# A change to a kernel

A Trainium2 kernel in Tile for eight cores. Each change is traced through the code before it is run; then its result is given, and at the end why.

## The inputs

From the reference program:

~~~python
kernel_name = 'mk_conv_attn_hybrid_d2_conv_nhwc96_b0d37e'
~~~

The reference program's inputs, by name, type and shape, before any split over the cores:

~~~text
x: bfloat16 [4, 64, 64, 96]
L0_conv_ln_gamma: bfloat16 [96]
L0_conv_ln_beta: bfloat16 [96]
L0_conv_W_in: bfloat16 [96, 4896]
L0_conv_b_in: bfloat16 [4896]
L0_conv_W_out: bfloat16 [96, 96]
L0_conv_b_out: bfloat16 [96]
L1_attn_Wqkv: bfloat16 [96, 288]
L1_attn_bqkv: bfloat16 [288]
L1_attn_Wff: bfloat16 [96, 96]
L1_attn_bff: bfloat16 [96]
L1_ffn_W1: bfloat16 [384, 96]
L1_ffn_b1: bfloat16 [384]
L1_ffn_W2: bfloat16 [96, 384]
L1_ffn_b2: bfloat16 [96]
~~~

## The kernel

This version passes the check below.

~~~python
import numpy as np
import ml_dtypes
import concourse.bass as bass
from concourse import mybir
from concourse.libnrt import get_dma_mask_from_physical, logical_to_physical_core_id
from concourse.libnrt import PhysicalAddress
BF = mybir.dt.bfloat16
F32 = mybir.dt.float32
F16 = mybir.dt.float16
U16 = mybir.dt.uint16
AL = mybir.AluOpType
AF = mybir.ActivationFunctionType
ET = mybir.EngineType
LNEXP = "natural_log_exp_and_others"
NU = 24
PLAN = ((0, 2, 0, 0, 128), (2, 4, 1, 0, 128), (4, 6, 2, 0, 128), (6, 7, 3, 0, 64), (7, 8, 3, 64, 64))
ONE_BF2 = float(np.array([1, 1], ml_dtypes.bfloat16).view(np.float32)[0])
ONE_HF2 = float(np.array([1, 1], np.float16).view(np.float32)[0])
C = 96
H = 48
T = 4096
CH = 512
NCH = T // CH
NG = 4
GRP = 512
MAGIC = float(3 * 2 ** 30)
def input_shard_spec():
    return {"x": (("core_a", "core_b"), None, None, None)}
def _tables():
    bf = np.zeros((128, 128 + 144 + 96 + 96 + 64 + 96 + 64 * 12), np.float32)
    off = {}
    pos = 0
    def put(name, arr):
        nonlocal pos
        off[name] = (pos, arr.shape[0], arr.shape[1])
        bf[: arr.shape[0], pos:pos + arr.shape[1]] = arr
        pos += arr.shape[1]
    put("ident", np.eye(128, dtype=np.float32))
    ind = np.zeros((128, 144), np.float32)
    for cg in range(3):
        for p in range(128):
            ind[p, cg * 48 + cg * 16 + p // 8] = 1.0
    put("ind", ind)
    j = -1.0 / 96.0
    jhi = float(np.float32(j).astype(ml_dtypes.bfloat16))
    put("jhi", np.full((96, 96), jhi, np.float32))
    put("jlo", np.full((96, 96), j - jhi, np.float32))
    oh = np.zeros((96, 64), np.float32)
    for k in range(8):
        oh[:, k * 8 + k] = 1.0
    put("oh", oh)
    hm = np.zeros((96, 96), np.float32)
    for h in range(6):
        hm[h * 16:(h + 1) * 16, h * 16:(h + 1) * 16] = 16.0
    put("hm", hm)
    sel = np.zeros((8, 8 * 96), np.float32)
    for k in range(8):
        sel[k, k * 96:(k + 1) * 96] = 1.0
    put("sel", sel)
    f = np.zeros((96, 288), np.float32)
    f[:, 0:96] = np.eye(96) - 1.0 / 96.0
    for c in range(96):
        g = c // 3
        f[g * 3:(g + 1) * 3, 96 + c] = 1.0 / 3.0
    f[:, 192:288] = np.eye(96)
    return bf.astype(ml_dtypes.bfloat16), off, f
def kernel(tc, ins, outs):
    nc = tc.nc
    out = outs[0]
    x = ins["x"]
    tab, off, ftab = _tables()
    tab_d = nc.inline_tensor(tab, name="tab_bf")
    ftab_d = nc.inline_tensor(ftab, name="tab_f32")
    one_d = (nc.inline_tensor(np.ones((1, T), ml_dtypes.bfloat16), name="one_bf"),
             nc.inline_tensor(np.ones((1, T), np.float16), name="one_hf"))
    W_in, b_in = ins["L0_conv_W_in"], ins["L0_conv_b_in"]
    with (
        tc.sbuf_pool(name="const", bufs=1) as cp,
        tc.sbuf_pool(name="work", bufs=2) as wp,
    ):
        yo = cp.tile([H, NG * GRP], BF, name="yo")
        s1o = cp.tile([C, C], BF, name="s1o")
        gath = cp.tile([128, 8, NG, 384], BF, name="gath")
        with tc.collective(
            replica_groups=[list(range(8))],
            shared_outs=[yo[:], s1o[:], gath[:]],
            sems=6 + NG,
        ) as cc, tc.manual_schedule():
            body(nc, tc, cc, ins, out, x, tab, off, tab_d, ftab_d, one_d, W_in, b_in,
                 cp, wp, yo, s1o, gath)
def peer(arm, rank):
    logical = arm.logical - arm.logical % 8 + rank
    phys = logical_to_physical_core_id(logical, arm.node_id_4)
    pa = PhysicalAddress.from_phys(phys, node_id=arm.node_id_4)
    return pa, get_dma_mask_from_physical(arm.pa.phys, phys)
def body(nc, tc, cc, ins, out, x, tab, off, tab_d, ftab_d, one_d, W_in, b_in,
         cp, wp, yo, s1o, gath):
    nc.scalar.preload_act_table_set(LNEXP)
    ones = cp.tile([128, 512], BF, name="ones")
    nc.vector.memset(ones[:].bitcast(F32), ONE_BF2)
    tabs = cp.tile([128, tab.shape[1]], BF, name="tabs")
    nc.sync.dma_start(out=tabs[:, 0:128], in_=tab_d[:, 0:128])
    xt = cp.tile([128, 8, 4, C], BF, name="xt")
    xv = x.rearrange("b h w c -> (b h w) c").rearrange("(m p j) c -> p m j c", p=128, j=4)
    for i, eng in enumerate((nc.scalar, nc.sync, nc.scalar, nc.sync)):
        eng.dma_start(out=xt[:, 2 * i:2 * i + 2], in_=xv[:, 2 * i:2 * i + 2])
    nc.scalar.dma_start(out=tabs[:, 128:], in_=tab_d[:, 128:])
    ftabs = cp.tile([C, 288], F32, name="ftabs")
    nc.gpsimd.dma_start(out=ftabs[:], in_=ftab_d[:, :])
    def K(name):
        o, r, n = off[name]
        return tabs[0:r, o:o + n]
    ident = K("ident")
    i96 = ident[0:C, 0:C]
    hb_sp = nc.sync.partition_id() % 2
    hb_pe = nc.tensor.partition_id() % 2
    NW = 3 * H + 3 * 768
    W = cp.tile([128, NW], BF, name="W")
    nc.vector.memset(W[C:128, :].bitcast(F32), 0.0)
    b_in2 = b_in.rearrange("(o n) -> o n", o=1)
    big_in = W_in[:, 3 * C:].rearrange("c (k n) -> c k n", k=3)
    big_b = b_in2[:, 3 * C:].rearrange("c (k n) -> c k n", k=3)
    for base, dst in ((2 * C, 0), (0, H)):
        nc.sync.dma_start(out=W[0:C, dst:dst + H], in_=W_in[:, bass.ds(hb_sp * H + base, H)])
        nc.sync.dma_start(out=W[C:C + 1, dst:dst + H], in_=b_in2[:, bass.ds(hb_sp * H + base, H)])
    Wv = W[:, 3 * H:].rearrange("c (k n) -> c k n", k=3)
    nc.sync.dma_start(out=Wv[0:C], in_=big_in[:, :, bass.ds(hb_sp * 768, 768)])
    nc.sync.dma_start(out=Wv[C:C + 1], in_=big_b[:, :, bass.ds(hb_sp * 768, 768)])
    nc.sync.dma_start(out=W[0:C, 2 * H:3 * H], in_=W_in[:, bass.ds(hb_sp * H + C, H)])
    nc.sync.dma_start(out=W[C:C + 1, 2 * H:3 * H], in_=b_in2[:, bass.ds(hb_sp * H + C, H)])
    AO, BO, CO = 3 * H, 3 * H + 768, 3 * H + 1536
    xT = cp.tile([128, T], BF, name="xT")
    xn = cp.tile([128, T], F16, name="xn")
    nc.vector.memset(xT[C:128, :].bitcast(F32), ONE_BF2)
    ua = cp.tile([128, NG * GRP], BF, name="ua")
    gam8 = cp.tile([8, C], BF, name="gam8")
    nc.gpsimd.dma_start(out=gam8[:], in_=ins["L0_conv_ln_gamma"].rearrange("(o n) -> o n", o=1).to_broadcast([8, C]))
    betab = cp.tile([C, 1], BF, name="betab")
    nc.gpsimd.dma_start(out=betab[:], in_=ins["L0_conv_ln_beta"].rearrange("(n o) -> n o", o=1))
    w1 = cp.tile([128, 3, C], BF, name="w1")
    nc.gpsimd.dma_start(out=w1[:], in_=ins["L1_ffn_W1"].rearrange("(b p) c -> p b c", p=128))
    w2 = cp.tile([C, 384], BF, name="w2")
    nc.gpsimd.dma_start(out=w2[:], in_=ins["L1_ffn_W2"][:, :])
    b1 = cp.tile([128, 3, 1], BF, name="b1")
    nc.gpsimd.dma_start(out=b1[:], in_=ins["L1_ffn_b1"].rearrange("(b p o) -> p b o", p=128, o=1))
    b2 = cp.tile([128, C], BF, name="b2")
    nc.gpsimd.dma_start(out=b2[:], in_=ins["L1_ffn_b2"].rearrange("(o n) -> o n", o=1).to_broadcast([128, C]))
    Ib = cp.tile([128, C], BF, name="Ib")
    nc.vector.memset(Ib[C:128, :], 0.0)
    nc.gpsimd.dma_start(out=Ib[0:C, :], in_=tab_d[0:C, 0:C])
    nc.gpsimd.dma_start(out=Ib[C:C + 1, :], in_=ins["L0_conv_b_out"].rearrange("(o n) -> o n", o=1))
    Wqkv = cp.tile([128, 288], BF, name="Wqkv")
    nc.vector.memset(Wqkv[C:128, :], 0.0)
    nc.gpsimd.dma_start(out=Wqkv[0:C, :], in_=ins["L1_attn_Wqkv"][:, :])
    nc.gpsimd.dma_start(out=Wqkv[C:C + 1, :], in_=ins["L1_attn_bqkv"].rearrange("(o n) -> o n", o=1))
    Wff = cp.tile([C, C], BF, name="Wff")
    nc.gpsimd.dma_start(out=Wff[:], in_=ins["L1_attn_Wff"][:, :])
    bff = cp.tile([1, C], BF, name="bff")
    nc.gpsimd.dma_start(out=bff[:], in_=ins["L1_attn_bff"].rearrange("(o n) -> o n", o=1))
    nc.gpsimd.memset(xn[C:128, :].bitcast(F32), ONE_HF2)
    nc.gpsimd.memset(ua[C:128, :].bitcast(F32), ONE_BF2)
    Wo = cp.tile([H, 2, C], BF, name="Wo")
    nc.sync.dma_start(out=Wo[:, 0, :], in_=ins["L0_conv_W_out"][bass.ds(hb_sp * H, H), :])
    nc.sync.dma_start(out=Wo[:, 1, :], in_=ins["L0_conv_W_out"][bass.ds(H - hb_sp * H, H), :])
    eps = cp.tile([128, 2], F32, name="eps")
    nc.vector.memset(eps[:, 0:1], 1e-5)
    nc.vector.memset(eps[:, 1:2], 1e-3)
    du = cp.tile([C, T + 1], F16, name="du")
    nc.vector.memset(du[:, 0:1], 0.0)
    gd = cp.tile([H, T], F16, name="gd")
    ysb = [cp.tile([H, 2, 4 * p[4]], BF, name="ysb%d" % i) for i, p in enumerate(PLAN)]
    xo = cp.tile([128, NG * GRP], BF, name="xo")
    t_tok = cp.tile([128, NG, 4, C], F32, name="t_tok")
    u_tok = [cp.tile([PLAN[i][4], 4, C + 1], BF, name="u_tok%d" % i) for i in range(len(PLAN))]
    for u in u_tok:
        nc.gpsimd.memset(u[:, :, C:C + 1], 1.0)
    M = cp.tile([128, C], BF, name="M")
    nc.vector.memset(M[C:128, :], 0.0)
    W1T = cp.tile([C, 3, 128], F16, name="W1T")
    W2T = cp.tile([128, 3, C], F16, name="W2T")
    b1f = cp.tile([128, 3], F32, name="b1f")
    b2h = cp.tile([128, C], F16, name="b2h")
    WqT = cp.tile([C, C + 1], BF, name="WqT")
    s1 = cp.tile([C, C], BF, name="s1")
    n1 = cp.tile([C, C], BF, name="n1")
    e97 = cp.tile([1, C + 1], BF, name="e97")
    nc.vector.memset(e97[:], 0.0)
    nc.vector.memset(e97[:, C:C + 1], 1.0)
    def q_mul(ap16):
        u = ap16.bitcast(U16)
        nc.vector.tensor_scalar(u, u, MAGIC, MAGIC, AL.add, AL.subtract)
    def moments(src, n, name):
        bs = wp.tile([n, 4, 6], F32, name=name + "b")
        mv = wp.tile([n, 4, 2], F32, name=name + "m")
        for q in range(4):
            nc.vector.bn_stats(bs[:, q, :], src[:, q, :])
        for q in range(4):
            nc.vector.bn_aggr(mv[:, q, :], bs[:, q, :])
        return mv
    def rstd(mv, n, name):
        lv = wp.tile([n, 4], F32, name=name + "l")
        nc.scalar.activation(lv[:], mv[:, :, 1], AF.Ln, bias=eps[0:n, 0:1])
        r = wp.tile([n, 4], F32, name=name + "r")
        nc.scalar.activation(r[:], lv[:], AF.Exp, scale=-0.5)
        return r
    def center(dst, src, mv, r):
        for q in range(4):
            nc.vector.tensor_scalar(dst[:, q, :], src[:, q, :], mv[:, q, 0:1], r[:, q:q + 1], AL.subtract, AL.mult)
    idh = cp.tile([128, 128], F16, name="idh")
    nc.gpsimd.tensor_copy(idh[:], ident)
    Gs = cp.tile([C + 1, C + 1], F16, name="Gs")
    Hs = cp.tile([C + 1, C], BF, name="Hs")
    with (
        tc.psum_pool(name="psb", bufs=2) as psb,
        tc.psum_pool(name="psm", bufs=1) as psm,
    ):
        scan_phase(**{k: v for k, v in locals().items()})
    with tc.psum_pool(name="pst", bufs=1) as pst:
        tail_phase(**{k: v for k, v in locals().items() if k not in ("psb", "psm")})
def scan_phase(nc, tc, cc, ins, cp, wp, psb, psm, yo, s1o, xt, K, ident, i96, hb_pe, W, AO, BO, CO,
               gam8, betab, Wo, Ib, Wqkv, Wff, bff, w1, w2, b1, b2, eps, ones, xT, xn, ua, du, gd, ysb, xo, t_tok, u_tok,
               M, W1T, W2T, b1f, b2h, WqT, s1, n1, e97, q_mul, moments, rstd, center, Gs, Hs, ftabs, hb_sp, **_):
    def big(shape, dt, name):
        return psb.tile(shape, dt, name=name, tag="big")
    def misc(shape, name, dt=F32):
        return psm.tile(shape, dt, name=name, tag="misc", bufs=2)
    def warm(n):
        p = misc([128, CH], "warm")
        for _ in range(n):
            nc.tensor.matmul(p[:], ones[:, 0:128], ones[:], start=True, stop=True)
    warm(7)
    bst = cp.tile([C, 8, 6], F32, name="bst")
    for m in range(8):
        tp = big([C, 4, 128], BF, "tp") if m % 2 else misc([C, 4, 128], "tp", BF)
        for j in range(4):
            nc.tensor.transpose(tp[:, j, :], xt[:, m, j, :], ident)
        nc.vector.bn_stats(bst[:, m, :], tp[:].rearrange("c j p -> c (j p)"))
        nc.scalar.copy(xT[0:C, m * CH:(m + 1) * CH].rearrange("c (p j) -> c j p", j=4), tp[:])
    nc.sync.dma_start(out=xo[:].rearrange("c (k h w) -> c k h w", h=1, w=256),
                      in_=xT[:].rearrange("c (k h w) -> c k h w", h=2, w=256)[:, :, bass.ds(hb_sp, 1), :])
    st = cp.tile([C, 8], F32, name="st")
    nc.vector.bn_aggr(st[:, 0:2], bst[:].rearrange("c a b -> c (a b)"))
    nc.vector.scalar_tensor_tensor(st[:, 1:2], st[:, 0:1], st[:, 0:1], st[:, 1:2], AL.mult, AL.add)
    warm(3)
    gs = misc([C, 2], "gs")
    nc.tensor.matmul(gs[:], ftabs[:, 96:192], st[:, 0:2], start=True, stop=True)
    nc.vector.tensor_copy(st[:, 2:4], gs[:])
    nc.vector.scalar_tensor_tensor(st[:, 4:5], st[:, 2:3], st[:, 2:3], st[:, 3:4], AL.mult, AL.subtract)
    nc.scalar.activation(st[:, 5:6], st[:, 4:5], AF.Ln, bias=eps[0:C, 0:1], scale=-1.0)
    nc.scalar.activation(st[:, 6:7], st[:, 5:6], AF.Exp, scale=-0.5)
    W1 = cp.tile([128, C], F16, name="Wcen")
    nc.vector.memset(W1[C:128, :], 0.0)
    nc.vector.scalar_tensor_tensor(st[:, 7:8], st[:, 2:3], -1.0, st[:, 6:7], AL.mult, AL.mult)
    nc.vector.tensor_scalar(W1[0:C, :], ftabs[:, 0:96], st[:, 6:7], None, AL.mult)
    warm(7)
    po = misc([1, C], "po")
    nc.tensor.matmul(po[:], st[:, 7:8], ftabs[:, 0:96], start=True, stop=True)
    nc.vector.tensor_copy(W1[C:C + 1, :], po[:])
    selg = cp.tile([8, 8, C], F16, name="selg")
    nc.gpsimd.tensor_tensor(selg[:], K("sel").rearrange("p (a b) -> p a b", a=8),
                            gam8[:, None, :].to_broadcast([8, 8, C]), AL.mult)
    betaf = cp.tile([C, 1], F32, name="betaf")
    nc.gpsimd.tensor_copy(betaf[:], betab[:])
    oh = K("oh").rearrange("p (a b) -> p a b", a=8)
    vs = psm.tile([8, CH], F32, name="vs", tag="kv", bufs=1)
    sqs = []
    def square_sum(i):
        for j in range(2):
            m = 2 * i + j
            nc.tensor.matmul(vs[:], oh[:, m, :], sqs[i][:, j, :], start=(m == 0), stop=(m == 7))
    for i in range(4):
        zp = big([C, 2, CH], F32, "zp")
        for j in range(2):
            m = 2 * i + j
            nc.tensor.matmul(zp[:, j, :], W1[:], xT[:, m * CH:(m + 1) * CH], start=True, stop=True)
        sq = wp.tile([C, 2, CH], BF, name="sq")
        nc.scalar.activation(sq[:], zp[:], AF.Square)
        nc.vector.tensor_copy(xn[0:C, 2 * i * CH:2 * (i + 1) * CH].rearrange("c (a b) -> c a b", a=2), zp[:])
        sqs.append(sq)
        if i:
            square_sum(i - 1)
    warm(2)
    square_sum(3)
    warm(5)
    lv = wp.tile([8, CH], F32, name="lv", bufs=1)
    nc.scalar.activation(lv[:], vs[:], AF.Ln, bias=eps[0:8, 1:2], scale=1.0 / 96.0)
    rf = wp.tile([8, CH], F16, name="rf", bufs=1)
    nc.scalar.activation(rf[:], lv[:], AF.Exp, scale=-0.5)
    w1h = cp.tile([128, 3, C], F16, name="w1h")
    w1b = cp.tile([128, 3, C], BF, name="w1b")
    w2h = cp.tile([C, 384], F16, name="w2h")
    w2b = cp.tile([C, 384], BF, name="w2b")
    b1h = cp.tile([128, 3], F16, name="b1h")
    for h_, o_ in ((w1h[:], w1[:]), (w2h[:], w2[:]), (b1h[:], b1[:, :, 0]), (b2h[:], b2[:])):
        nc.vector.tensor_copy(h_, o_)
    for h_ in (w1h, w2h, b1h, b2h):
        q_mul(h_[:])
    nc.vector.tensor_copy(w1b[:], w1h[:])
    nc.vector.tensor_copy(w2b[:], w2h[:])
    nc.vector.tensor_copy(b1f[:], b1h[:])
    def weights(b):
        tp = misc([C, 128], "tw1", BF)
        nc.tensor.transpose(tp[:], w1b[:, b, :], ident)
        tp2 = misc([128, C], "tw2", BF)
        nc.tensor.transpose(tp2[:], w2b[:, b * 128:(b + 1) * 128], i96)
        yield
        nc.scalar.copy(W1T[:, b, :], tp[:])
        nc.scalar.copy(W2T[:, b, :], tp2[:])
    def wq():
        tq = misc([C, C + 1], "tq", BF)
        nc.tensor.transpose(tq[:], Wqkv[0:C + 1, 0:C], ident[0:C + 1, 0:C + 1])
        yield
        nc.scalar.copy(WqT[:], tq[:])
    def scale(m):
        sl = slice(m * CH, (m + 1) * CH)
        rb = misc([C, CH], "rb")
        nc.tensor.matmul(rb[:], selg[:, m, :], rf[:], start=True, stop=True)
        yield
        nc.vector.tensor_tensor(xn[0:C, sl], xn[0:C, sl], rb[:], AL.mult)
    def shift(m):
        yield
        sl = slice(m * CH, (m + 1) * CH)
        eng = nc.vector if m < 2 else nc.gpsimd
        eng.tensor_scalar(xn[0:C, sl], xn[0:C, sl], 1.0, betaf[:], AL.mult, AL.add)
    def delta(m):
        sl = slice(m * CH, (m + 1) * CH)
        dup = misc([C, CH], "dup")
        nc.tensor.matmul(dup[:], W[:, 0:C], xn[:, sl], start=True, stop=True)
        yield
        nc.scalar.copy(du[:, m * CH + 1:(m + 1) * CH + 1], dup[:])
    def gate(m):
        sl = slice(m * CH, (m + 1) * CH)
        gp = misc([H, CH], "gp")
        nc.tensor.matmul(gp[:], W[:, C:C + H], xn[:, sl], start=True, stop=True)
        yield
        gsb[m] = wp.tile([H, CH], F16, name="gsb")
        nc.scalar.activation(gsb[m][:], gp[:], AF.Sigmoid)
    def gate_mul(m):
        yield
        sl = slice(m * CH, (m + 1) * CH)
        nc.vector.tensor_tensor(gd[:, sl], gsb[m][:], du[0:H, m * CH + 1:(m + 1) * CH + 1], AL.mult)
    rows, gsb = {}, {}
    def spread(m):
        yield
        c0 = m * CH
        dbc = wp.tile([128, 3, CH], F16, name="dbc")
        ubc = wp.tile([128, 3, CH], F16, name="ubc")
        for cg in range(3):
            nc.sync.dma_start(out=dbc[:, cg, :],
                              in_=du[cg * 16:(cg + 1) * 16, c0:c0 + CH].rearrange("(a o) t -> a o t", o=1).to_broadcast([16, 8, CH]))
            nc.sync.dma_start(out=ubc[:, cg, :],
                              in_=du[H + cg * 16:H + (cg + 1) * 16, c0 + 1:c0 + 1 + CH].rearrange("(a o) t -> a o t", o=1).to_broadcast([16, 8, CH]))
        rows[m] = dbc, ubc
    ind = K("ind").rearrange("p (a b) -> p a b", a=3)
    a_s, b_s, c_s, ap_, bp_, g_, cg_, yp_ = ({} for _ in range(8))
    groups = ((AO, "pa", a_s, 3), (BO, "pb", b_s, 3), (CO, "pc", c_s, 4))
    def proj(k, which):
        m, cg = divmod(k, 3)
        c0 = m * CH
        for base, name, dst, bufs in groups[which]:
            p = big([128, 2, CH], F32, name)
            for sh in range(2):
                o = base + cg * 256 + sh
                nc.tensor.matmul(p[:, sh, :], W[:, o:o + 255:2], xn[:, c0:c0 + CH], start=True, stop=True)
            dst[k] = wp.tile([128, 2, CH], F16, name=name + "s", bufs=bufs)
            nc.scalar.copy(dst[k][:], p[:])
    def mul_a(k):
        m, cg = divmod(k, 3)
        ap_[k] = wp.tile([128, 2, CH], F16, name="ap_")
        nc.vector.tensor_tensor(ap_[k][:], a_s.pop(k)[:], rows[m][0][:, cg:cg + 1, :].to_broadcast([128, 2, CH]), AL.mult)
    def mul_b(k):
        m, cg = divmod(k, 3)
        bp_[k] = wp.tile([128, 2, CH], F16, name="bp_", bufs=3)
        nc.gpsimd.tensor_tensor(bp_[k][:], b_s.pop(k)[:], rows[m][1][:, cg:cg + 1, :].to_broadcast([128, 2, CH]), AL.mult)
    def scan(k, sh):
        if sh == 0:
            g_[k] = wp.tile([128, 2, CH], BF, name="g%d" % (k % 3))
        init = 0.0 if k < 3 else g_[k - 3][:, sh, CH - 1:CH]
        nc.vector.tensor_tensor_scan(g_[k][:, sh, :], ap_[k][:, sh, :], bp_[k][:, sh, :], init, AL.mult, AL.add)
    def mul_c(k):
        cg_[k] = wp.tile([128, 2, CH], BF, name="cgp", bufs=3)
        eng = nc.vector if k % 3 == 0 or k >= 22 else nc.gpsimd
        eng.tensor_tensor(cg_[k][:], c_s.pop(k)[:], g_[k][:], AL.mult)
    def total(k):
        m, cg = divmod(k, 3)
        if cg == 0:
            yp_[m] = psm.tile([H, CH], F32, name="yp", tag="y", bufs=1)
        for sh in range(2):
            nc.tensor.matmul(yp_[m][:], ind[:, cg, :], cg_[k][:, sh, :],
                             start=(cg == 0 and sh == 0), stop=(cg == 2 and sh == 1))
    def finish(m):
        c0 = m * CH
        i = next(i for i, p in enumerate(PLAN) if p[0] <= m < p[1])
        o = (m - PLAN[i][0]) * 256
        nc.vector.tensor_tensor(ysb[i][:, :, o:o + 256],
                                yp_[m][:].rearrange("c (h w) -> c h w", h=2),
                                gd[:, c0:c0 + CH].rearrange("c (h w) -> c h w", h=2), AL.mult)
    def send(i):
        yield
        k0, k1 = PLAN[i][0:2]
        for arm in tc.SwitchCoreId([ET.Pool], n=128):
            r = arm.logical % 8
            pa, mask = peer(arm, r ^ 1)
            cc.remote_dma(yo[:, k0 * 256:k1 * 256], ysb[i][:, 1 - r % 2, :], remote_sem=cc.sems[i],
                          pid=pa.pnc, routing_id=pa.rid, dma_engine_mask=mask)
    def arrive(i):
        yield
        k0, k1 = PLAN[i][0:2]
        cc.wait_inc(cc.sems[i], 16, acquire=[yo[:, k0 * 256:k1 * 256]])
    gram = [None]
    parts = {}
    def post_sum(i):
        k0, k1, grp, p0, n = PLAN[i]
        tp = parts[i, "tp"] = misc([n, 4, C], "tps")
        for q in range(4):
            c0, c1 = k0 * 256 + q, k1 * 256
            nc.tensor.matmul(tp[:, q, :], xo[:, c0:c1:4], Ib[:], start=True, stop=False)
            nc.tensor.matmul(tp[:, q, :], ysb[i][:, bass.ds(hb_pe, 1), q::4], Wo[:, 0, :], start=False, stop=False)
            nc.tensor.matmul(tp[:, q, :], yo[:, c0:c1:4], Wo[:, 1, :], start=False, stop=True)
        yield
        nc.scalar.copy(t_tok[p0:p0 + n, grp], tp[:])
        parts[i, "mv"] = moments(tp, n, "pu")
    def post_rstd(i):
        yield
        parts[i, "r"] = rstd(parts[i, "mv"], PLAN[i][4], "pu")
    def post_norm(i):
        yield
        center(u_tok[i][:, :, 0:C], parts[i, "tp"], parts[i, "mv"], parts[i, "r"])
    def post_gram(i):
        k0, k1, grp, p0, n = PLAN[i]
        if gram[0] is None:
            gram[0] = psm.tile([C + 1, C + 1], F32, name="gram", tag="kv", bufs=1)
        for q in range(4):
            nc.tensor.matmul(gram[0][:], u_tok[i][:, q, :], u_tok[i][:, q, :],
                             start=(i == 0 and q == 0), stop=(i == len(PLAN) - 1 and q == 3))
        ut = misc([C, 4, n], "ut", BF)
        for q in range(4):
            nc.tensor.transpose(ut[:, q, :], u_tok[i][:, q, 0:C], ident[0:n, 0:n])
        yield
        nc.scalar.copy(ua[0:C, grp * GRP:(grp + 1) * GRP].rearrange("c (q p) -> c q p", q=4)[:, :, p0:p0 + n], ut[:])
    jobs = {}
    def at(slot, fn, *args):
        jobs.setdefault(slot, []).append((fn, args))
    def table():
        yield
        nc.scalar.preload_act_table_set(LNEXP)
    for m in range(2, 8):
        at(m - 2, scale, m)
        at(m - 1, shift, m)
        at(m, delta, m)
        at(3 * m - 3, spread, m)
    for m in range(8):
        s = m if m < 2 else 7 + m // 2
        at(s, gate, m)
        at(s + 1, gate_mul, m)
    at(12, table)
    for b in range(3):
        at(14 + b, weights, b)
    at(17, wq)
    for i, s in enumerate((9, 14, 20, 23, 25)):
        for d, fn in enumerate((send, arrive, post_sum, post_rstd, post_norm, post_gram)):
            at(s + d, fn, i)
    def run(fn, *args):
        for _ in fn(*args):
            pass
    run(scale, 0)
    run(shift, 0)
    run(delta, 0)
    run(spread, 0)
    run(scale, 1)
    run(shift, 1)
    proj(0, slice(0, 3))
    run(delta, 1)
    run(spread, 1)
    proj(1, slice(0, 3))
    mul_b(0)
    mul_a(0)
    last = max(jobs)
    NEED = {"weights": 2}
    NEED.update(dict.fromkeys(("shift", "gate_mul", "spread", "send", "arrive", "post_rstd", "post_norm", "table"), 0))
    for k in range(last + 1):
        if k + 2 < NU:
            proj(k + 2, slice(0, 1))
        if 0 <= k - 2 < NU:
            total(k - 2)
        now = []
        for fn, args in jobs.get(k, ()):
            need = NEED.get(fn.__name__, 1)
            while now and sum(n for _, n in now) + need > 2:
                next(now.pop(0)[0], None)
            job = fn(*args)
            next(job, None)
            now.append((job, need))
        if k + 2 < NU:
            proj(k + 2, slice(1, 3))
        if k < NU:
            scan(k, 0)
        if k + 1 < NU:
            mul_b(k + 1)
            mul_a(k + 1)
        if k < NU:
            scan(k, 1)
        if 0 <= k - 1 < NU:
            mul_c(k - 1)
        if 0 <= k - 2 < NU and (k - 2) % 3 == 2:
            finish((k - 2) // 3)
        for job, _ in now:
            next(job, None)
    nc.scalar.mul(Gs[:], gram[0][:], 1.0 / 64.0)
    hp = misc([C + 1, C], "hp")
    nc.tensor.matmul(hp[:], Gs[:], Wqkv[0:C + 1, C:2 * C], start=True, stop=True)
    nc.scalar.copy(Hs[:], hp[:])
    sp = misc([C, C], "sp")
    nc.tensor.matmul(sp[:], Wqkv[0:C + 1, 2 * C:3 * C], Hs[:], start=True, stop=True)
    nc.vector.tensor_tensor(s1[:], sp[:], K("hm"), AL.mult)
    for arm in tc.SwitchCoreId([ET.Pool], n=128):
        pa, mask = peer(arm, (arm.logical % 8) ^ 1)
        cc.remote_dma(s1o[:], s1[:], remote_sem=cc.sems[5], pid=pa.pnc, routing_id=pa.rid, dma_engine_mask=mask)
    cc.wait_inc(cc.sems[5], 16, acquire=[s1o[:]])
    n1p = misc([C, C], "n1p")
    nc.tensor.matmul(n1p[:], s1[:], Wff[:], start=True, stop=False)
    nc.tensor.matmul(n1p[:], s1o[:], Wff[:], start=False, stop=True)
    nc.vector.tensor_copy(n1[:], n1p[:])
    mp = misc([C + 1, C], "mp")
    nc.tensor.matmul(mp[:], WqT[:], n1[:], start=True, stop=False)
    nc.tensor.matmul(mp[:], e97[:], bff[:], start=False, stop=True)
    nc.vector.tensor_copy(M[0:C + 1, :], mp[:])
def tail_phase(nc, tc, cc, out, cp, wp, pst, gath, t_tok, ua, M, W1T, W2T, b1f, b2h, idh,
               q_mul, moments, rstd, center, **_):
    ov = out.rearrange("b h w c -> b (h w c)").rearrange("b (k h q e) -> b k h q e", k=8, h=2, q=64)
    def group(grp):
        hold = {}
        def attend():
            t2p = pst.tile([128, 4, C], F32, name="t2p", bufs=2)
            for q in range(4):
                o = grp * GRP + q * 128
                nc.tensor.matmul(t2p[:, q, :], ua[:, o:o + 128], M[:], start=True, stop=True)
            t2 = hold["t2"] = wp.tile([128, 4, C], F32, name="t2", bufs=4)
            nc.vector.tensor_tensor(t2[:], t2p[:], t_tok[:, grp], AL.add)
            hold["mv"] = moments(t2, 128, "fu")
        def normal():
            r = rstd(hold["mv"], 128, "fu")
            xk = hold["xk"] = wp.tile([128, 4, C], F16, name="xk")
            center(xk, hold["t2"], hold["mv"], r)
            q_mul(xk[:])
        def turn():
            xp = pst.tile([C, 4, 128], F16, name="xp")
            for q in range(4):
                nc.tensor.transpose(xp[:, q, :], hold["xk"][:, q, :], idh[:])
            hold["xq"] = wp.tile([C, GRP], F16, name="xq")
            nc.scalar.copy(hold["xq"][:].rearrange("c (q p) -> c q p", q=4), xp[:])
        def hidden():
            h1 = wp.tile([128, 3, GRP], F16, name="h1", bufs=1)
            h2 = hold["h2"] = wp.tile([128, 3, GRP], F16, name="h2")
            for b in range(3):
                hp = pst.tile([128, GRP], F32, name="hp", bufs=3)
                nc.tensor.matmul(hp[:], W1T[:, b, :], hold["xq"][:], start=True, stop=True)
                nc.scalar.copy(h1[:, b, :], hp[:])
                if b == 0:
                    nc.scalar.activation(h2[:, b, :], h1[:, b, :], AF.Relu, bias=b1f[:, b:b + 1])
                else:
                    nc.vector.tensor_scalar(h2[:, b, :], h1[:, b, :], b1f[:, b:b + 1], 0.0, AL.add, AL.max)
            q_mul(h2[:])
        def final():
            h2 = hold["h2"]
            yq = pst.tile([128, 4, C], F32, name="yq", bufs=2)
            for q in range(4):
                for b in range(3):
                    nc.tensor.matmul(yq[:, q, :], h2[:, b, q * 128:(q + 1) * 128], W2T[:, b, :],
                                     start=(b == 0), stop=(b == 2))
            y1 = wp.tile([128, 4, C], F16, name="y1")
            nc.scalar.copy(y1[:], yq[:])
            y2 = wp.tile([128, 4, C], F16, name="y2")
            nc.gpsimd.tensor_tensor(y2[:], y1[:], b2h[:, None, :].to_broadcast([128, 4, C]), AL.add)
            fin = hold["fin"] = gath[:, 0, grp, :]
            nc.gpsimd.tensor_tensor(fin.rearrange("p (a b) -> p a b", a=4), hold["t2"][:], y2[:], AL.add)
        def ship():
            fin = hold["fin"]
            sem = cc.sems[6 + grp]
            for arm in tc.SwitchCoreId([ET.Pool, ET.SP], n=128):
                r = arm.logical % 8
                if r == 0:
                    cnt = 0
                    for s in range(1, 8):
                        ps = logical_to_physical_core_id(arm.logical + s, arm.node_id_4)
                        cnt += bin(get_dma_mask_from_physical(ps, arm.pa.phys)).count("1")
                    cc.wait_inc(sem, cnt, acquire=[gath[:]])
                    for kk in range(2):
                        for h in range(2):
                            nc.sync.dma_start(out=ov[:, 2 * grp + kk, h].rearrange("b q e -> q b e"),
                                              in_=gath[kk * 64:(kk + 1) * 64, h:8:2, grp, :])
                else:
                    pa, mask = peer(arm, 0)
                    cc.remote_dma(gath[:, r, grp, :], fin, remote_sem=sem,
                                  pid=pa.pnc, routing_id=pa.rid, dma_engine_mask=mask)
        return [attend, normal, turn, hidden, final, ship]
    stages = [group(grp) for grp in range(NG)]
    for step in range(NG + 5):
        for grp in range(NG):
            if 0 <= step - grp < 6:
                stages[grp][step - grp]()
~~~

## The check

Each version is built for the chip and then run in the instruction-level simulator with its race detector on. The run must end, and the outputs must be finite and agree with the reference within bounds. A version can fail by a data race, a semaphore race, a deadlock, NaN or inf, wrong values, a read of memory that it has not written, or a refusal by the build. The simulator fills memory that was never written with NaN and refuses most reads of bytes that still belong to an earlier tile. Tile gives a tile its slot at its first write; tiles of one tag take their slots in the order in which the code first writes them, while other ready work may be reordered; a deadlock over slots is found when the kernel is built.

## Change 1, to the kernel above

~~~diff
--- before.py
+++ after.py
@@ -80,10 +80,12 @@
     ):
         yo = cp.tile([H, NG * GRP], BF, name="yo")
         s1o = cp.tile([C, C], BF, name="s1o")
-        gath = cp.tile([128, 8, NG, 384], BF, name="gath")
+        gath = [cp.tile([128, 8, 384], BF, name="gath%d" % g) for g in range(NG)]
+        for g in gath:
+            nc.gpsimd.memset(g[:].rearrange("p a b -> p (a b)").bitcast(F32), 0.0)
         with tc.collective(
             replica_groups=[list(range(8))],
-            shared_outs=[yo[:], s1o[:], gath[:]],
+            shared_outs=[yo[:], s1o[:], *[g[:] for g in gath]],
             sems=6 + NG,
         ) as cc, tc.manual_schedule():
             body(nc, tc, cc, ins, out, x, tab, off, tab_d, ftab_d, one_d, W_in, b_in,
@@ -418,8 +420,8 @@
             nc.tensor.matmul(tp[:, q, :], ysb[i][:, bass.ds(hb_pe, 1), q::4], Wo[:, 0, :], start=False, stop=False)
             nc.tensor.matmul(tp[:, q, :], yo[:, c0:c1:4], Wo[:, 1, :], start=False, stop=True)
         yield
+        parts[i, "mv"] = moments(tp, n, "pu")
         nc.scalar.copy(t_tok[p0:p0 + n, grp], tp[:])
-        parts[i, "mv"] = moments(tp, n, "pu")
     def post_rstd(i):
         yield
         parts[i, "r"] = rstd(parts[i, "mv"], PLAN[i][4], "pu")
@@ -433,6 +435,9 @@
         for q in range(4):
             nc.tensor.matmul(gram[0][:], u_tok[i][:, q, :], u_tok[i][:, q, :],
                              start=(i == 0 and q == 0), stop=(i == len(PLAN) - 1 and q == 3))
+        yield
+    def post_turn(i):
+        k0, k1, grp, p0, n = PLAN[i]
         ut = misc([C, 4, n], "ut", BF)
         for q in range(4):
             nc.tensor.transpose(ut[:, q, :], u_tok[i][:, q, 0:C], ident[0:n, 0:n])
@@ -455,11 +460,12 @@
         at(s + 1, gate_mul, m)
     at(12, table)
     for b in range(3):
-        at(14 + b, weights, b)
-    at(17, wq)
-    for i, s in enumerate((9, 14, 20, 23, 25)):
-        for d, fn in enumerate((send, arrive, post_sum, post_rstd, post_norm, post_gram)):
-            at(s + d, fn, i)
+        at(18 + b, weights, b)
+    at(18, wq)
+    for i, s in enumerate((9, 13, 19, 22, 25)):
+        for d, fn in enumerate((send, arrive, post_sum, post_rstd, post_norm, post_gram, post_turn)):
+            if fn is not post_turn or i < 4:
+                at(s + d, fn, i)
     def run(fn, *args):
         for _ in fn(*args):
             pass
@@ -477,7 +483,7 @@
     mul_a(0)
     last = max(jobs)
     NEED = {"weights": 2}
-    NEED.update(dict.fromkeys(("shift", "gate_mul", "spread", "send", "arrive", "post_rstd", "post_norm", "table"), 0))
+    NEED.update(dict.fromkeys(("shift", "gate_mul", "spread", "send", "arrive", "post_rstd", "post_norm", "post_gram", "table"), 0))
     for k in range(last + 1):
         if k + 2 < NU:
             proj(k + 2, slice(0, 1))
@@ -516,6 +522,7 @@
     for arm in tc.SwitchCoreId([ET.Pool], n=128):
         pa, mask = peer(arm, (arm.logical % 8) ^ 1)
         cc.remote_dma(s1o[:], s1[:], remote_sem=cc.sems[5], pid=pa.pnc, routing_id=pa.rid, dma_engine_mask=mask)
+    run(post_turn, 4)
     cc.wait_inc(cc.sems[5], 16, acquire=[s1o[:]])
     n1p = misc([C, C], "n1p")
     nc.tensor.matmul(n1p[:], s1[:], Wff[:], start=True, stop=False)
@@ -572,30 +579,34 @@
             nc.scalar.copy(y1[:], yq[:])
             y2 = wp.tile([128, 4, C], F16, name="y2")
             nc.gpsimd.tensor_tensor(y2[:], y1[:], b2h[:, None, :].to_broadcast([128, 4, C]), AL.add)
-            fin = hold["fin"] = gath[:, 0, grp, :]
+            fin = gath[grp][:, 0, :]
             nc.gpsimd.tensor_tensor(fin.rearrange("p (a b) -> p a b", a=4), hold["t2"][:], y2[:], AL.add)
-        def ship():
-            fin = hold["fin"]
-            sem = cc.sems[6 + grp]
-            for arm in tc.SwitchCoreId([ET.Pool, ET.SP], n=128):
-                r = arm.logical % 8
-                if r == 0:
+        return attend, normal, turn, hidden, final
+    def ship(grp):
+        for arm in tc.SwitchCoreId([ET.Pool], n=128):
+            r = arm.logical % 8
+            if r == 0:
+                if grp > 0:
                     cnt = 0
                     for s in range(1, 8):
                         ps = logical_to_physical_core_id(arm.logical + s, arm.node_id_4)
                         cnt += bin(get_dma_mask_from_physical(ps, arm.pa.phys)).count("1")
-                    cc.wait_inc(sem, cnt, acquire=[gath[:]])
-                    for kk in range(2):
-                        for h in range(2):
-                            nc.sync.dma_start(out=ov[:, 2 * grp + kk, h].rearrange("b q e -> q b e"),
-                                              in_=gath[kk * 64:(kk + 1) * 64, h:8:2, grp, :])
-                else:
-                    pa, mask = peer(arm, 0)
-                    cc.remote_dma(gath[:, r, grp, :], fin, remote_sem=sem,
-                                  pid=pa.pnc, routing_id=pa.rid, dma_engine_mask=mask)
-        return [attend, normal, turn, hidden, final, ship]
+                    cc.wait_inc(cc.sems[5 + grp], cnt, acquire=[gath[grp - 1][:]])
+            elif grp < NG:
+                pa, mask = peer(arm, 0)
+                cc.remote_dma(gath[grp][:, r, :], gath[grp][:, 0, :], remote_sem=cc.sems[6 + grp],
+                              pid=pa.pnc, routing_id=pa.rid, dma_engine_mask=mask)
+        if grp > 0:
+            for kk in range(2):
+                for h in range(2):
+                    eng = nc.sync if h == 0 or grp < NG else nc.scalar
+                    eng.dma_start(out=ov[:, 2 * grp - 2 + kk, h].rearrange("b q e -> q b e"),
+                                  in_=gath[grp - 1][kk * 64:(kk + 1) * 64, h:8:2, :])
     stages = [group(grp) for grp in range(NG)]
-    for step in range(NG + 5):
-        for grp in range(NG):
-            if 0 <= step - grp < 6:
-                stages[grp][step - grp]()
+    for step in range(NG + 6):
+        for lag in (1, 3, 0, 4, 2):
+            grp = step - lag
+            if 0 <= grp < NG:
+                stages[grp][lag]()
+        if step >= 5:
+            ship(step - 5)
~~~

### Trace

1. The hunks, in order.
   - `gath` becomes four tiles `[128, 8, 384]` BF, each zeroed by `nc.gpsimd.memset`; `shared_outs` lists the four.
   - `post_sum`: `moments` now comes before the copy into `t_tok`.
   - `post_gram` is split. The transposes (tag misc) and the `ua` copy move to `post_turn`.
   - Slots move: weights to 18..20, `wq` to 18, PLAN starts to 9, 13, 19, 22, 25. `post_turn` is scheduled for i < 4.
   - NEED of `post_gram` becomes 0.
   - `run(post_turn, 4)` follows the s1 send.
   - Tail: `ship(grp)` switches Pool only, waits for group grp-1, and sends group grp. The output DMAs leave the arm, so every core runs them, a few on the scalar queue. The stage order is lags 1, 3, 0, 4, 2 over `range(NG + 6)`.

2. Space and operands of the gath tiles. One tile is 8*384*2 = 6144 B per partition; four are 24576 B, equal to the former 8*4*384*2. The rearranged view is 3072 BF elements, which bitcasts to 1536 F32. It lies in SBUF, so GpSimd may write it. No growth.

3. Could a send be traced before its `ysb` is finished? `finish(m)` runs at k = 3m+4, after the slot's `scan` and `total`, and before the closing `for job, _ in now`. The last m of each PLAN entry is 1, 3, 5, 6, 7, so the finishes fall at 7, 13, 19, 22, 25. Sends are at 9, 13, 19, 22, 25, four of them in the same slot. `send` begins with `yield`, so its body runs in the closing loop unless popped early. Slot 13 holds `post_norm(0)` and `send(1)`, both need 0, so nothing pops. Slot 19 holds `weights(1)` need 2, `post_turn(1)` need 1, `send(2)` need 0; the turn pops only the weights, and the send then sees 1+0. Slot 22 has needs 0 only. Slot 25 has `post_turn(2)`, `post_rstd(3)`, `send(4)`, sum 1. Each send follows its finish.

4. Misc tag, two buffers. A `tps` tile lives from `post_sum` (s+2) to `post_norm` (s+4): slots 11-13, 15-17, 21-23, 24-26, 27-29. `weights` needs both buffers at once; does a tps live in 18, 19 or 20? No, they fall in the gap. In slot 18, `weights(0)` (2) is popped before `wq` (1), and `post_gram(1)` takes none. In slot 19 the weights are popped before the turn. Gates end at slot 10 and deltas at 7, so they never meet a tps.

5. `post_turn` against a live tps. In slot 15, turn(0) is inserted before `post_sum(1)`: two tiles, two buffers. In slot 25, turn(2) runs beside tps(3): two. In slot 28, turn(3) runs beside tps(4): two. In slot 24, tps(2) was last read by `post_norm(2)` in slot 23, so tps(3) has a buffer. After the loop hp, sp, ut and n1p follow each other; hp's reader (the copy to `Hs`) and sp's reader (the `s1` multiply) are traced before the third and fourth need a slot. No cycle.

6. The gram. Its matmuls run in slots 14, 18, 24, 27, 30 in order of i; start at i=0,q=0, stop at i=4,q=3. Its kv slot was last held by `vs`, whose Ln read is before the loop. `Gs` is read after slot 30.

7. `ua` and `t_tok`. Turns 0..3 write their columns in slots 15, 19, 25, 28; turn 4 writes the second half of group 3 before `tail_phase`. Its source `u_tok[4]` is normalised in slot 29. The ones row is set early. So `attend(3)` reads fully written columns. In `post_sum` both orders only read `tp`; VectorE and ScalarE reading one bank would collide, but Tile serialises same-bank pairs of two engines.

8. `WqT`, `W1T`, `W2T`, moved later: `WqT` is read at `mp` after slot 30, `W1T` in `hidden` and `W2T` in `final`. Written at 18..20. The Ln/Exp preload at slot 12 is still inserted before `post_rstd(0)` in slot 12, and the last Sigmoid is in slot 10.

9. Tail order. At step s: normal(s-1), hidden(s-3), attend(s), final(s-4), turn(s-2). Each stage's predecessor ran one step earlier. xk: normal(g+1) precedes turn(g), two live, two slots; normal(g+2) comes a step later. h2: hidden(g+1) precedes final(g), two live, two slots. t2 has four slots for four groups. xq, h1, xp, hp and yq are consumed within their limits. PSUM: 2+1+3+2 = 8 banks, unchanged.

10. `ship`. Steps 5..9 call ship(0..4). ship(0) sends group 0, whose final ran at step 4. ship(1) waits `cc.sems[6]` for group 0 on core 0 and sends group 1 elsewhere; ship(4) waits `sems[9]` and sends nothing. Senders use `sems[6 + grp]`, waiters `sems[5 + grp]`: matching indices 6..9, each with one group's senders and one wait. Output index `2 * grp - 2 + kk` covers 0..7 for grp 1..4.

11. Can Pool on core 0 wait for ever? Peers send group g-1 without waiting for core 0 in the tail, and the pair exchanges come earlier on all cores. No cycle. Empty arms at ship(0) root and ship(4) peers carry no `wait_inc`.

12. Output DMAs outside the arm: what orders them after the remote bytes on core 0? The arm's `cc.wait_inc(..., acquire=[gath[grp - 1][:]])` marks the whole tile as acquired on Pool, and the later DMA on sync or scalar reads that tile, so Tile has a dependency from the switch. The removed SP arm carried only those DMAs.

13. On the seven other cores the DMAs read rows 1..7, which no peer writes there. Who writes those bytes? The memset, and row 0 comes from `final`. So no unwritten read; the outgoing remote DMA only reads row 0. Those cores write their own `out`, which the earlier version left unwritten on them, so only the root's copy can count.

14. Could the memset on core 0 overwrite an arriving row? It is traced before `tc.collective`, which takes the same tiles as shared outs, and peers send only at their step 5, long after exchanging data. The printed lines do not show how the collective signals readiness; nothing printed lets a peer write before entry. `final` on core 0 writes only row 0, disjoint from peers' rows.

15. Weighing: no certain fault appears. The riskiest access is the unconditional read of `gath[grp - 1]` by the output DMAs. The acquire in the root's arm closes it on core 0 and the memset closes it on the others. The tightest schedule point is the send in its finish's own slot, closed by the leading `yield`. The forecast is a pass, with some doubt left on how the wait in a Pool-only switch and the memset before the collective are ordered.

Verdict before the run: it passes the check (chance of passing: 79 in 100).

### Result

The version passed the check.

## Why change 1 passed

A near version deadlocked:

~~~text
concourse.bass_interp.DeadlockException: Deadlock detected!
Tile tw2_1334 (needed by I-1335, InstMatmult from kernel.py::307) is waiting for a slot of tag 'misc' of pool 'psm' (bufs=2); all of that tag's slots are held by tps_1281, tw1_1332.
If the tiles on a line above must be live at the same time, raise bufs= for their tag or give some of them another tag.
Core 0, ins I-1337, InstMatmult from kernel.py::366 deadlocked waiting for instruction I-1335, InstMatmult from kernel.py::307 to start in instruction I-1337
Core 0, ins I-1338, InstMatmult from kernel.py::366 deadlocked waiting for instruction I-1337, InstMatmult from kernel.py::366 to start in instruction I-1338
[cut]
~~~

From that version to this one:

~~~diff
--- before.py
+++ after.py
@@ -461,6 +461,6 @@
     at(12, table)
     for b in range(3):
-        at(14 + b, weights, b)
-    at(17, wq)
+        at(18 + b, weights, b)
+    at(18, wq)
     for i, s in enumerate((9, 13, 19, 22, 25)):
         for d, fn in enumerate((send, arrive, post_sum, post_rstd, post_norm, post_gram, post_turn)):
~~~

The tightest place is the `misc` tag, which has `bufs=2`. `weights(b)` takes both buffers: `tw1` and `tw2` are transposed before the `yield`, and their copies come after it. A `tps` tile lives from `post_sum` (s+2) to `center` in `post_norm` (s+4).

With starts 9, 13, 19, 22, 25, these spans are slots 11-13, 15-17, 21-23, 24-26 and 27-29. `at(18 + b, weights, b)` uses 18, 19, 20, the gap between the second and third spans. In slots 18 and 19, NEED 2 pops `weights` before `wq` or `post_turn(1)` takes a tile. `wq` at 18 also falls in the gap.

The near version kept `at(14 + b, weights, b)`. There `weights(2)` falls in slot 16, inside the 15-17 span, while `post_norm(1)` comes in slot 17. The message has `tw2_1334` waiting while `tps_1281` and `tw1_1332` hold the tag, and later matmuls waiting behind it. The message gives no slot, but by the code this `tps` is `post_sum(1)` and this `tw2` is `weights(2)`: in slot 14 no `tps` is live, and in slot 15 `weights(1)` is popped before `post_sum(1)` takes its tile.

The passing kernel had `weights` at 14 to 16, but its start of 14 put `post_sum(1)` in slot 16, behind `weights(2)`, which NEED popped first.

That two tiles fill the tag comes from the message and the `bufs=2` line; that each keeps its slot until its last reader is done is how Tile releases a tile.

The trace in hindsight. Step 4 decided it: it counted the tps spans and found 18 to 20 free, the very gap that the near version missed.

Step 12 is false where it says the acquire "marks the whole tile as acquired on Pool": `cc.wait_inc` executes nothing by default and holds no engine. It declares a count, and the later reads of `gath[grp - 1]` wait for it. As the reads follow the join, they wait for the largest count over the arms, and the join pads the others.

Step 11's "Can Pool on core 0 wait for ever?" rests on the same wrong picture: `cc.wait_inc` puts no Pool wait there. The same holds where steps 1 and 10 say that `ship` waits. Step 15 calls the send in its finish's own slot the tightest schedule point; the near version shows that the `misc` tag was the point where a slot choice deadlocked.

Step 13's "only the root's copy can count" and step 14's account of the collective's entry are guesses. The pass settles the simulator's ordering of the output reads; the chip is not run.

To carry over. When jobs that share a two-buffer PSUM tag are moved between slots, write out the slot span of each tile from first write to last reader, and check that a job needing both buffers falls where no other tile of the tag is live.
